# A change to a kernel

A Trainium2 kernel in raw Bass. Each change is traced through the code before it is run; then its result is given, and at the end why.

## The inputs

From the reference program:

~~~python
kernel_name = 'mk_conv_preact_d1_conv_nchw128_r2_c775bd'
_drawn_inputs = setup_inputs
def setup_inputs(seed: int=0):
    np.random.seed(seed)
    _w = jnp.asarray
    def _rec_inputs():
        import jax
        import jax.numpy as jnp
        _gk = jax.random.key(seed)
        x = -0.0002091 + 1 * jax.random.normal(jax.random.fold_in(_gk, 1), (32, 64, 56, 56), jnp.float32)
        return x
    x = _rec_inputs()
    def _L0_conv_setup():
        import jax, jax.numpy as jnp
        import numpy as np
        from jax import lax
        BN_EPS = 1e-05
        W_BITS = 8
        def quantize_weight(w, bits):
            qmax = 2.0 ** (bits - 1) - 1.0
            scale = jnp.max(jnp.abs(w)) / qmax
            wq = jnp.round(w / scale) * scale
            return w + lax.stop_gradient(wq - w)
        def conv3x3(x, w, b):
            y = lax.conv_general_dilated(x, w, window_strides=(1, 1), padding=((1, 1), (1, 1)), dimension_numbers=('NCHW', 'OIHW', 'NCHW'))
            return y + b[None, :, None, None]
        def batchnorm(x, gamma, beta):
            mu = jnp.mean(x, axis=(0, 2, 3), keepdims=True)
            var = jnp.var(x, axis=(0, 2, 3), keepdims=True)
            xhat = (x - mu) * lax.rsqrt(var + BN_EPS)
            return gamma[None, :, None, None] * xhat + beta[None, :, None, None]
        key = jax.random.key(seed)
        ks = jax.random.split(key, 5)
        N, C, H, W = (32, 64, 56, 56)
        x = jax.random.normal(ks[0], (N, C, H, W), dtype=jnp.float32)
        w1 = jax.random.normal(ks[1], (C, C, 3, 3), dtype=jnp.float32) * 0.05
        b1 = jax.random.normal(ks[2], (C,), dtype=jnp.float32) * 0.01
        w2 = jax.random.normal(ks[3], (C, C, 3, 3), dtype=jnp.float32) * 0.05
        b2 = jax.random.normal(ks[4], (C,), dtype=jnp.float32) * 0.01
        return {'x': x, 'w1': w1, 'b1': b1, 'gamma1': jnp.ones((C,), jnp.float32), 'beta1': jnp.zeros((C,), jnp.float32), 'w2': w2, 'b2': b2, 'gamma2': jnp.ones((C,), jnp.float32), 'beta2': jnp.zeros((C,), jnp.float32)}
    _L0_conv_all = _L0_conv_setup()
    _L0_conv_in = {k: v for k, v in _L0_conv_all.items() if k in ('w1', 'b1', 'gamma1', 'beta1', 'w2', 'b2', 'gamma2', 'beta2')}
    del _L0_conv_all
    return {'x': x, 'L0_conv_w1': _L0_conv_in['w1'], 'L0_conv_b1': _L0_conv_in['b1'], 'L0_conv_gamma1': _L0_conv_in['gamma1'], 'L0_conv_beta1': _L0_conv_in['beta1'], 'L0_conv_w2': _L0_conv_in['w2'], 'L0_conv_b2': _L0_conv_in['b2'], 'L0_conv_gamma2': _L0_conv_in['gamma2'], 'L0_conv_beta2': _L0_conv_in['beta2']}
def setup_inputs(seed=0):
    import zlib
    import numpy as np
    out = dict(_drawn_inputs(seed))
    spreads = {'L0_conv_gamma1': (1.0, 0.2),
     'L0_conv_beta1': (0.0, 0.1),
     'L0_conv_gamma2': (1.0, 0.2),
     'L0_conv_beta2': (0.0, 0.1)}
    factors = {}
    for name, (base, spread) in spreads.items():
        noise = np.random.default_rng([zlib.crc32(name.encode()), seed]).standard_normal(out[name].shape)
        drawn = base * np.exp(spread * noise) if base else spread * noise
        out[name] = jnp.asarray(drawn.astype(out[name].dtype))
    for name, factor in factors.items():
        out[name] = (out[name] * factor).astype(out[name].dtype)
    return out
~~~

## The kernel

This version passes the check below. Parts that the changes do not touch are left out, as marked.

~~~python
from contextlib import ExitStack
import concourse.bass as bass
from concourse import mybir
F32 = mybir.dt.float32
F16 = mybir.dt.float16
BF16 = mybir.dt.bfloat16
U32 = mybir.dt.uint32
ALU = mybir.AluOpType
ACT = mybir.ActivationFunctionType
AX = mybir.AxisListType
P = 128
BODY = 4
GN_EPS = 1e-5
BN_EPS = 1e-5
QMAX = 127.0
ROUND = 12582912.0
GN_SCALE = 512.0
BN_SCALE = 64.0
def conv_block_kernel(nc, x, w1, b1, g1, be1, w2, b2, g2, be2, out):
    NIMG, C, H, W = x.shape
    assert C == 64 and H % 2 == 0
    J = H // 2
    KB = J + 1
    WP = W + 2
    PIX = J * W
    ROWS_PER_BANK = 7
    NCH = J // ROWS_PER_BANK
    CH = ROWS_PER_BANK * W
    NPAIR = NCH // 2
    assert J % (2 * ROWS_PER_BANK) == 0 and NIMG % BODY == 0 and CH <= 512
    RES = 20
    SPILL = NIMG - RES
    assert RES % BODY == 0 and SPILL % BODY == 0 and SPILL <= RES - 2 * BODY + BODY
    GRP = 2
    with ExitStack() as ctx:
        def sb(name, shape, dt):
            return ctx.enter_context(nc.sbuf_tensor(name, shape, dt))
        def psum(name, shape, dt):
            return ctx.enter_context(nc.psum_tensor(name, shape, dt))
        def sem(name):
            return ctx.enter_context(nc.semaphore(name))
        y1_spill = nc.dram_tensor("y1_spill", [SPILL, P, PIX], F32, kind="Internal").ap()
        y2_spill = nc.dram_tensor("y2_spill", [SPILL, C, H, W], F32, kind="Internal").ap()
# ... lines 44 to 55 left out
        par = sb("par", [P, 6], F32)
        wstat = sb("wstat", [P, 8], F32)
        qscale = sb("qscale", [P, 2], F32)
        evac_scale = sb("evac_scale", [P, 2], F32)
        pow2 = sb("pow2", [P, 2], F32)
        pabs = sb("pabs", [P, 2], F32)
        gn_tup = sb("gn_tup", [P, 2, 4, 6], F32)
        gn_mv = sb("gn_mv", [P, 2, 2], F32)
        gn_sq = sb("gn_sq", [P, 2], F32)
        gn_g = sb("gn_g", [P, 2, 2], F32)
        gn_var = sb("gn_var", [P, 2], F32)
        gn_sd = sb("gn_sd", [P, 2], F32)
        gn_tmp = sb("gn_tmp", [P, 4, 2], F32)
        gn_s = sb("gn_s", [P, 2], F32)
        gn_b = sb("gn_b", [P, 2], F32)
        gn_s_all = sb("gn_s_all", [P, NIMG], F32)
        gn_b_all = sb("gn_b_all", [P, NIMG], F32)
        skip_s = sb("skip_s", [P, NIMG], F32)
# ... lines 74 to 85 left out
        masks_zeroed = sem("masks_zeroed")
        masks_made = sem("masks_made")
        pads_zeroed = sem("pads_zeroed")
        wprep = sem("wprep")
        absmax_ready = sem("absmax_ready")
        absmax_all = sem("absmax_all")
# ... lines 92 to 98 left out
        gn_moments = sem("gn_moments")
        gn_combined = sem("gn_combined")
        gn_step_b = sem("gn_step_b")
        gn_copied = sem("gn_copied")
        gn_var_ready = sem("gn_var_ready")
        gn_sd_ready = sem("gn_sd_ready")
        gn_coef_ready = sem("gn_coef_ready")
        act_ready = [sem(f"act_ready{n}") for n in (1, 2)]
# ... lines 107 to 114 left out
        bn_sums = [sem(f"bn_sums{n}") for n in (1, 2)]
# ... lines 116 to 129 left out
        def odd_even(ap):
            return ap.rearrange("c (j h) w -> h c j w", h=2)
        def run_slots(eng, start, stop, body):
            n = (stop - start) // BODY
            if n >= 2 and (stop - start) % BODY == 0:
                with eng.Fori(0, n) as it:
                    for k in range(BODY):
                        body(it * BODY + (start + k), start + k)
            else:
                for i in range(start, stop):
                    body(i, i)
        def image_of(q, r):
            return q if r < SPILL else q + SPILL if r < RES else q - RES + SPILL
# ... lines 143 to 145 left out
        def _(sp):
            def load_x(j, r):
                b = r % 4
                if r >= 4:
                    sp.wait_ge(act_ready[0], j - 3)
                src = odd_even(x[j])
                sp.dma_start(xin[0:C, b, 1:KB, :], src[1]).then_inc(x_loaded[b], 16)
                sp.dma_start(xin[C:P, b, 0:J, :], src[0]).then_inc(x_loaded[b], 16)
            for h in range(2):
                sp.dma_start(wraw[0][C * h:C * h + C, :], w1.rearrange("o i a b -> o (i a b)")).then_inc(weights_loaded[0], 16)
            for j in range(3):
                load_x(j, j)
            for col, v in enumerate((b1, g1, be1, b2, g2, be2)):
                for h in range(2):
                    sp.dma_start(par[C * h:C * h + C, col:col + 1], v.rearrange("(c a) -> c a", a=1)).then_inc(params_loaded, 16)
            for h in range(2):
                sp.dma_start(wraw[1][C * h:C * h + C, :], w2.rearrange("o i a b -> o (i a b)")).then_inc(weights_loaded[1], 16)
            for j in range(3, 5):
                load_x(j, j)
            def pass1(i, r):
                if r + 5 < NIMG:
                    load_x(i + 5, r + 5)
                b = r % 2
                sp.wait_ge(pair_evac[0][1], i + 1)
                done = stage_stored[0][b]
                if r < SPILL:
                    for h in range(2):
                        sp.dma_start(y1_spill[i, C * h:C * h + C, :],
                                     stage[C * h:C * h + C, b].rearrange("p j w -> p (j w)")).then_inc(done, 16)
                else:
                    base = (i - SPILL) * KB
                    sp.dma_start(slots_sb[0:C, bass.ds(base + 1, J), :], stage[C:P, b]).then_inc(done, 16)
                    sp.dma_start(slots_sb[C:P, bass.ds(base, J), :], stage[0:C, b]).then_inc(done, 16)
            run_slots(sp, 0, BODY, pass1)
            run_slots(sp, BODY, SPILL, pass1)
# ... lines 181 to 185 left out
            def load_y1(p, r):
                b = r % 4
                base = (p - RES) * KB
                img = p - RES
                sp.dma_start(slots_sb[0:C, bass.ds(base + 1, J), :],
                             y1_spill[img, C:P, :].rearrange("p (j w) -> p j w", w=W)).then_inc(y1_loaded[b], 16)
                sp.dma_start(slots_sb[C:P, bass.ds(base, J), :],
                             y1_spill[img, 0:C, :].rearrange("p (j w) -> p j w", w=W)).then_inc(y1_loaded[b], 16)
            def load_x3(q, r, img):
                b = r % 4
                if r >= 4:
                    sp.wait_ge(out_ready, q - 3)
                src = x[img].rearrange("c (h r) w -> h c r w", h=2)
                for h in range(2):
                    sp.dma_start(xin[C * h:C * h + C, b, 0:J, :], src[h]).then_inc(x3_loaded[b], 16)
            def pass2(i, r):
                if RES <= r + 4 < NIMG:
                    sp.wait_ge(act_ready[1], i + 1)
                    load_y1(i + 4, r + 4)
                b = r % 2
                sp.wait_ge(pair_evac[1][1], i + 1)
                done = stage_stored[1][b]
                if r < SPILL:
                    dst = odd_even(y2_spill[i])
                    for h in range(2):
                        for part in range(2):
                            sp.dma_start(dst[h][:, part * J // 2:(part + 1) * J // 2, :],
                                         stage[C * h:C * h + C, b, part * J // 2:(part + 1) * J // 2]).then_inc(done, 16)
                else:
                    base = (i if r < RES else i - RES) * KB
                    for h in range(2):
                        for part in range(2):
                            sp.dma_start(
                                slots_sb[C * part:C * part + C, bass.ds(base + h, J // 2, 2), :],
                                stage[C * h:C * h + C, b, part * J // 2:(part + 1) * J // 2]).then_inc(done, 16)
            run_slots(sp, 0, SPILL, pass2)
            run_slots(sp, SPILL, RES - BODY, pass2)
            run_slots(sp, RES - BODY, RES, pass2)
            sp.wait_ge(act_ready[0], NIMG)
            for q in range(4):
                load_x3(q, q, q)
# ... lines 227 to 230 left out
            def store_out(q, r):
                sp.wait_ge(out_ready, q + 1)
                dst = out[image_of(q, r)].rearrange("c (h r) w -> h c r w", h=2)
                for h in range(2):
                    sp.dma_start(dst[h], ubuf[r % 4][C * h:C * h + C]).then_inc(out_stored[r % 4], 16)
            def pass3(q, r):
                n, m = q + 4, r + 4
                load_x3(n, m, image_of(n, m))
                if m >= RES:
                    for h in range(2):
                        sp.dma_start(slots_sb[C * h:C * h + C, bass.ds((n - RES) * KB, J), :],
                                     y2_spill[n - RES].rearrange("c (h r) w -> h c r w", h=2)[h]).then_inc(y2_loaded[m % 4], 16)
                store_out(q, r)
# ... lines 244 to 247 left out
            for b in range(4):
                sp.wait_ge(out_stored[b], 8 * NIMG)
        @block.gpsimd
        def _(pool):
            nc.gpsimd.memset(ident[:, :], 0.0).then_inc(masks_zeroed, 1)
            nc.gpsimd.memset(gn_avg[:, :], 0.0).then_inc(masks_zeroed, 1)
            nc.gpsimd.memset(bn_avg[:, :], 0.0).then_inc(masks_zeroed, 1)
            zeroed = 0
            for n in range(2):
                for padding in (wpad[n][:, :, 0:5:4, :], hi[:, n, :, 0:WP:WP - 1], lo[:, n, :, 0:WP:WP - 1],
                                act[0:C, n, 0, :], act[C:P, n, KB - 1, :]):
                    if zeroed:
                        pool.wait_ge(pads_zeroed, zeroed)
                    nc.gpsimd.memset(padding, 0.0).then_inc(pads_zeroed, 1)
                    zeroed += 1
            pool.wait_ge(masks_zeroed, 3)
            made = 0
            def diagonal(m, pattern, base, fill):
                nonlocal made
                if made:
                    pool.wait_ge(masks_made, made)
                nc.gpsimd.affine_select(out=m, in_=m, compare_op=ALU.not_equal, fill=fill, base=base,
                                        pattern=pattern, channel_multiplier=1).then_inc(masks_made, 1)
                made += 1
            diagonal(ident[:, :], [[-1, C]], 0, 1.0)
            for other_half in (0, C, -C):
                for second in range(GRP):
                    diagonal(gn_avg[:, :].rearrange("p (h g e) -> p h g e", h=2, e=GRP),
                             [[-C, 2], [-GRP, C // GRP], [0, GRP]], other_half - second, 0.25)
                diagonal(bn_avg[:, :], [[-1, P]], other_half, 0.5 * BODY / NIMG)
            assert made == 10
            for n in range(2):
                pool.wait_ge(absmax_ready, n + 1)
                nc.gpsimd.partition_all_reduce(wstat[:, n + 2:n + 3], wstat[:, n:n + 1], P,
                                               bass.bass_isa.ReduceOp.max).then_inc(absmax_all, 1)
        @block.scalar
        def _(sc):
            def split_hi(ph, i, r):
                k = r % 2
                sc.wait_ge(act_ready[ph], i + 1)
                if r >= 2:
                    sc.wait_ge(pair_done[ph][1], i - 1)
                nc.scalar.copy(hi[:, k, :, 1:1 + W], act[:, k]).then_inc(hi_ready[ph], 1)
            def normalise(ph, i, r, rows, func, scale, bias):
                k = r % 2
                if r >= 2:
                    sc.wait_ge(lo_ready[ph], i - 1)
                nc.scalar.activation(act[:, k, 1:J, :], rows(0, P, 1, J), func, bias=bias(0, P), scale=scale(0, P))
                nc.scalar.activation(act[C:P, k, 0, :], rows(C, P, 0, 1), func, bias=bias(C, P), scale=scale(C, P))
                nc.scalar.activation(act[0:C, k, J, :], rows(0, C, J, KB), func, bias=bias(0, C),
                                     scale=scale(0, C)).then_inc(act_ready[ph], 1)
            def normalise_x(i, r):
                m = r % 2
                sc.wait_ge(gn_coef_ready, i + 2 - m)
                normalise(0, i, r, lambda a, b, k0, k1: xin[a:b, r % 4, k0:k1, :].rearrange("p k w -> p (k w)") if k1 - k0 == 1 else xin[a:b, r % 4, k0:k1, :],
                          ACT.Identity, lambda a, b: gn_s[a:b, m:m + 1], lambda a, b: gn_b[a:b, m:m + 1])
            def normalise_y1(i, r):
                if r >= RES:
                    sc.wait_ge(y1_loaded[r % 4], i * 8 + (32 - 8 * (r % 4) - 8 * RES))
                else:
                    sc.wait_ge(stage_stored[0][r % 2], (i - r % 2) * 16 + (16 * SPILL + 32))
                base = (i if r < RES else i - RES) * KB
                normalise(1, i, r, lambda a, b, k0, k1: slots_sb[a:b, bass.ds(base + k0, k1 - k0), :],
                          ACT.Relu, lambda a, b: A1[a:b, :], lambda a, b: B1[a:b, :])
            def evacuate(ph, i, r, p):
                b = r % 2
                if p == 0 and r >= 2:
                    sc.wait_ge(stage_stored[ph][b], (i - b) * (16 if ph == 0 else 32))
                    sc.wait_ge(stage_read[ph], i - 1)
                if p == 0 and r < 2 and ph == 1:
                    sc.wait_ge(stage_stored[0][b], 16 * NIMG)
                sc.wait_ge(pair_done[ph][p], i + 1)
                rows = 2 * ROWS_PER_BANK
                nc.scalar.activation(
                    stage[:, b, p * rows:(p + 1) * rows, :].rearrange("q (n j) w -> q n (j w)", n=2),
                    conv_ps[:, 2 * p:2 * p + 2, 0:CH], ACT.Identity, bias=par[:, 3 * ph:3 * ph + 1],
                    scale=evac_scale[:, ph:ph + 1]).then_inc(pair_evac[ph][p], 1)
            def gn_sqrt(i, r):
                sc.wait_ge(gn_var_ready, i + 4)
                nc.scalar.activation(gn_sd[:, :], gn_var[:, :], ACT.Sqrt).then_inc(gn_sd_ready, 2)
            def pass1(i, r):
                if 0 <= r + 1 < NIMG:
                    split_hi(0, i + 1, r + 1)
                if r % 2 == 0 and r + 3 < NIMG:
                    gn_sqrt(i, r)
                if r >= 0:
                    evacuate(0, i, r, 0)
                if r + 2 < NIMG:
                    normalise_x(i + 2, r + 2)
                if r >= 0:
                    evacuate(0, i, r, 1)
            sc.wait_ge(pads_zeroed, 10)
            run_slots(sc, -2, 0, pass1)
            sc.wait_ge(params_loaded, 12 * 16)
            sc.wait_ge(evac_scale_ready, 1)
            run_slots(sc, 0, 2, pass1)
            run_slots(sc, 2, NIMG - 2, pass1)
            run_slots(sc, NIMG - 2, NIMG, pass1)
            def bn_sqrt(ph):
                sc.wait_ge(bn_var_ready[ph], 1)
                nc.scalar.activation(bn_sd[:, ph:ph + 1], bn_w[:, ph, 3:4], ACT.Sqrt).then_inc(bn_sd_ready[ph], 1)
            bn_sqrt(0)
            sc.wait_ge(bn_coef_ready[0], 1)
            sc.wait_ge(evac_scale_ready, 2)
            def pass2(i, r):
                if 0 <= r + 1 < NIMG:
                    split_hi(1, i + 1, r + 1)
                if r >= 0:
                    evacuate(1, i, r, 0)
                if r + 2 < NIMG:
                    normalise_y1(i + 2, r + 2)
                if r >= 0:
                    evacuate(1, i, r, 1)
            run_slots(sc, -2, 2, pass2)
            run_slots(sc, 2, RES - 2, pass2)
            run_slots(sc, RES - 2, NIMG - 2, pass2)
            run_slots(sc, NIMG - 2, NIMG, pass2)
            bn_sqrt(1)
            sc.wait_ge(skip_coef, 2)
            def pass3(q, r):
                if r >= 4:
                    sc.wait_ge(out_stored[r % 4], (q - r % 4) * 8)
                if r >= RES:
                    sc.wait_ge(y2_loaded[r % 4], q * 8 + (32 - 8 * (r % 4) - 8 * RES))
                if r < SPILL:
                    sc.wait_ge(stage_stored[1][r % 2], (q - r % 2) * 32 + (32 * RES + 64))
                if r == 2 or r == 3:
                    sc.wait_ge(stage_stored[1][r % 2], 32 * NIMG)
                base = (q if r < RES else q - RES) * KB
                img = image_of(q, r)
                nc.scalar.activation(ubuf[r % 4], slots_sb[:, bass.ds(base, J), :], ACT.Identity,
                                     bias=skip_b[:, bass.ds(img, 1)], scale=A2).then_inc(u_ready, 1)
            run_slots(sc, 0, BODY, pass3)
            run_slots(sc, BODY, SPILL, pass3)
# ... lines 382 to 384 left out
        def _(dve):
            steps = 0
            def setup_step(ins):
                nonlocal steps
                steps += 1
                ins.then_inc(wprep, 1)
                dve.wait_ge(wprep, steps)
            def weight_absmax(n):
                dve.wait_ge(weights_loaded[n], 32)
                nc.vector.tensor_reduce(wstat[:, n:n + 1], wraw[n][:, :], AX.X, ALU.max,
                                        apply_absolute_value=True).then_inc(absmax_ready, 1)
            def quantise(n):
                dve.wait_ge(absmax_all, n + 1)
                setup_step(nc.vector.tensor_scalar(qscale[:, n:n + 1], wstat[:, n + 2:n + 3], 1.0 / QMAX, None, ALU.mult))
                setup_step(nc.vector.reciprocal(wstat[:, n + 4:n + 5], qscale[:, n:n + 1]))
                setup_step(nc.vector.tensor_scalar(wraw[n][0:C, :], wraw[n][0:C, :], wstat[0:C, n + 4:n + 5], ROUND,
                                                   ALU.mult, ALU.add))
                dve.wait_ge(pads_zeroed, 10)
                nc.vector.tensor_scalar(
                    wpad[n][:, :, 1:4, :].rearrange("o kx ky i -> o i ky kx"),
                    wraw[n][0:C, :].rearrange("o (i ky kx) -> o i ky kx", ky=3, kx=3), ROUND, None,
                    ALU.subtract).then_inc(quantised, 1)
                nc.vector.tensor_scalar(evac_scale[:, n:n + 1], qscale[:, n:n + 1],
                                        1.0 / (GN_SCALE, BN_SCALE)[n], None, ALU.mult).then_inc(evac_scale_ready, 1)
            def power_of_two():
                dve.wait_ge(params_loaded, 12 * 16)
                setup_step(nc.vector.tensor_reduce(pabs[:, 0:1], par[:, 1:3], AX.X, ALU.add, apply_absolute_value=True))
                setup_step(nc.vector.tensor_scalar(pabs[:, 1:2].bitcast(U32), pabs[:, 0:1].bitcast(U32), 0x7F800000, None,
                                                   ALU.bitwise_and))
                setup_step(nc.vector.tensor_scalar(pow2[:, 0:1], pabs[:, 1:2], 2.0 ** -60, None, ALU.max))
                setup_step(nc.vector.reciprocal(pabs[:, 0:1], pow2[:, 0:1]))
                setup_step(nc.vector.tensor_scalar(pow2[:, 1:2], pabs[:, 0:1], BN_SCALE, None, ALU.mult))
            def weight_matrices(n):
                dve.wait_ge(transposed, n + 1)
                if n == 0:
                    nc.vector.tensor_copy(wmat[0][:, :, :, :], wt_ps[0][:, :, :, :]).then_inc(wmat_ready, 1)
                else:
                    nc.vector.tensor_scalar(wmat[1][:, :, :, :], wt_ps[1][:, :, :, :], pow2[:, 0:1], None,
                                            ALU.mult).then_inc(wmat_ready, 1)
            def gn_stats(i, r):
                b, m = r % 4, r % 2
                dve.wait_ge(x_loaded[b], i * 8 + (32 - 8 * b))
                if m == 0 and r >= 2:
                    dve.wait_ge(gn_moments, i)
                third = (J - 1) // 3
                for t in range(3):
                    nc.vector.bn_stats(gn_tup[:, m, t, :], xin[:, b, 1 + t * third:1 + (t + 1) * third, :].rearrange("p k w -> p (k w)"))
                nc.vector.bn_stats(gn_tup[C:P, m, 3, :], xin[C:P, b, 0, :])
                nc.vector.bn_stats(gn_tup[0:C, m, 3, :], xin[0:C, b, J, :]).then_inc(gn_tuples, 1)
            A_STEPS = 2
            def gn_chain_a_waits(i, r):
                dve.wait_ge(gn_tuples, i + 1)
                if r >= 3:
                    dve.wait_ge(gn_combined, i - 1)
            def gn_chain_a(i, r):
                for m in range(2):
                    ins = nc.vector.bn_aggr(gn_mv[:, m, :], gn_tup[:, m].rearrange("p a b -> p (a b)"))
                ins.then_inc(gn_step_a, 1)
                dve.wait_ge(gn_step_a, i)
                nc.vector.tensor_tensor(gn_sq[:, :], gn_mv[:, :, 0], gn_mv[:, :, 0], ALU.mult).then_inc(gn_step_a, 1)
                dve.wait_ge(gn_step_a, i + 1)
                nc.vector.tensor_tensor(gn_mv[:, :, 1], gn_mv[:, :, 1], gn_sq[:, :], ALU.add).then_inc(gn_moments, 2)
            B1_STEPS, B2_STEPS = 3, 7
            def chain(semaphore, base):
                n = 0
                def step(ins):
                    nonlocal n
                    n += 1
                    ins.then_inc(semaphore, 1)
                    dve.wait_ge(semaphore, base + n)
                return step
            def gn_chain_b1(i, r):
                step = chain(gn_step_b, (i + 2) * 5)
                dve.wait_ge(gn_combined, i + 4)
                if r >= 0:
                    dve.wait_ge(act_ready[0], i + 2)
                step(nc.vector.tensor_copy(gn_g[:, :, :].rearrange("p a b -> p (a b)"), stat_ps[:, 0:4]))
                step(nc.vector.tensor_tensor(gn_tmp[:, 0, :], gn_g[:, :, 0], gn_g[:, :, 0], ALU.mult))
                step(nc.vector.tensor_tensor(gn_tmp[:, 1, :], gn_g[:, :, 1], gn_tmp[:, 0, :], ALU.subtract))
                nc.vector.tensor_scalar(gn_var[:, :], gn_tmp[:, 1, :], 0.0, GN_EPS, ALU.max, ALU.add).then_inc(gn_var_ready, 2)
            def gn_chain_b2(i, r):
                step = chain(gn_step_b, (i + 2) * 5 + B1_STEPS)
                dve.wait_ge(gn_sd_ready, i + 4)
                step(nc.vector.reciprocal(gn_tmp[:, 2, :], gn_sd[:, :]))
                step(nc.vector.tensor_tensor(gn_tmp[:, 0, :], gn_tmp[:, 2, :], gn_tmp[:, 2, :], ALU.mult))
                step(nc.vector.tensor_tensor(gn_tmp[:, 1, :], gn_tmp[:, 0, :], gn_var[:, :], ALU.mult))
                step(nc.vector.tensor_scalar(gn_tmp[:, 3, :], gn_tmp[:, 1, :], -0.5 * GN_SCALE, 1.5 * GN_SCALE, ALU.mult, ALU.add))
                step(nc.vector.tensor_tensor(gn_s[:, :], gn_tmp[:, 3, :], gn_tmp[:, 2, :], ALU.mult))
                step(nc.vector.scalar_tensor_tensor(out=gn_b[:, :], in0=gn_g[:, :, 0], scalar=-1.0, in1=gn_s[:, :],
                                                    op0=ALU.mult, op1=ALU.mult))
                step(nc.vector.tensor_copy(gn_s_all[:, bass.ds(i + 2, 2)], gn_s[:, :]))
                nc.vector.tensor_copy(gn_b_all[:, bass.ds(i + 2, 2)], gn_b[:, :]).then_inc(gn_coef_ready, 2)
            def split_lo(ph, i, r):
                k = r % 2
                dve.wait_ge(hi_ready[ph], i + 1)
                nc.vector.tensor_tensor(lo[:, k, :, 1:1 + W], act[:, k], hi[:, k, :, 1:1 + W], ALU.subtract).then_inc(lo_ready[ph], 1)
            def bn_stats(ph, i, r, p):
                dve.wait_ge(pair_evac[ph][p], i + 1)
                if r % BODY == 0 and p == 0 and r >= BODY:
                    dve.wait_ge(bn_sums[ph], i)
                rows = ROWS_PER_BANK
                for c in range(2 * p, 2 * p + 2):
                    ins = nc.vector.bn_stats(bn_tup[:, (r % BODY) * NCH + c, :],
                                             stage[:, r % 2, c * rows:(c + 1) * rows, :].rearrange("q j w -> q (j w)"))
                if p == NPAIR - 1:
                    ins.then_inc(stage_read[ph], 1)
            def bn_accumulate(ph, i, r):
                step = chain(bn_step[ph], i - (BODY - 1) + 1)
                if r >= BODY:
                    dve.wait_ge(bn_sums[ph], i - (BODY - 1))
                dve.wait_ge(stage_read[ph], i + 1)
                nc.vector.memset(bn_sq[:, :], 0.0).then_inc(bn_step[ph], 1)
                step(nc.vector.bn_aggr(bn_mv[:, :], bn_tup[:, :, :].rearrange("p a b -> p (a b)")))
                step(nc.vector.tensor_tensor(bn_sq[:, :], bn_mv[:, 0:1], bn_mv[:, 0:1], ALU.mult))
                step(nc.vector.tensor_tensor(bn_mv[:, 1:2], bn_mv[:, 1:2], bn_sq[:, :], ALU.add))
                nc.vector.tensor_tensor(bn_acc[ph][:, :], bn_acc[ph][:, :], bn_mv[:, :], ALU.add).then_inc(bn_sums[ph], BODY)
            def bn_coefficients(ph):
                step = chain(bn_chain[ph], 0)
                v = lambda c: bn_w[:, ph, c:c + 1]
                gamma, beta = par[:, 3 * ph + 1:3 * ph + 2], par[:, 3 * ph + 2:3 * ph + 3]
                dve.wait_ge(bn_combined[ph], 1)
                step(nc.vector.tensor_copy(bn_w[:, ph, 0:2], stat_ps[:, 0:2]))
                step(nc.vector.tensor_tensor(v(2), v(0), v(0), ALU.mult))
                step(nc.vector.tensor_tensor(v(4), v(1), v(2), ALU.subtract))
                nc.vector.tensor_scalar(v(3), v(4), 0.0, BN_EPS, ALU.max, ALU.add).then_inc(bn_var_ready[ph], 1)
                dve.wait_ge(bn_sd_ready[ph], 1)
                step(nc.vector.reciprocal(v(5), bn_sd[:, ph:ph + 1]))
                step(nc.vector.tensor_tensor(v(6), v(5), v(5), ALU.mult))
                step(nc.vector.tensor_tensor(v(7), v(6), v(3), ALU.mult))
                step(nc.vector.tensor_scalar(v(8), v(7), -0.5, 1.5, ALU.mult, ALU.add))
                step(nc.vector.tensor_tensor(v(9), v(8), v(5), ALU.mult))
                step(nc.vector.tensor_tensor(v(6), v(9), gamma, ALU.mult))
                step(nc.vector.tensor_tensor(v(7), v(0), v(6), ALU.mult))
                step(nc.vector.tensor_tensor(v(8), beta, v(7), ALU.subtract))
                if ph == 0:
                    step(nc.vector.tensor_tensor(v(10), v(6), pow2[:, 1:2], ALU.mult))
                    nc.vector.tensor_tensor(v(11), v(8), pow2[:, 1:2], ALU.mult).then_inc(bn_coef_ready[ph], 1)
                else:
                    step(nc.vector.tensor_copy(v(10), v(6)))
                    nc.vector.tensor_scalar(skip_s[:, :], gn_s_all[:, :], 1.0 / GN_SCALE, None, ALU.mult).then_inc(skip_coef, 1)
                    nc.vector.tensor_scalar(skip_b[:, :], gn_b_all[:, :], 1.0 / GN_SCALE, v(8), ALU.mult, ALU.add).then_inc(skip_coef, 1)
            def pass1(i, r):
                if r % 2 == 0 and r + 3 < NIMG and r >= -2:
                    gn_chain_b1(i, r)
                if r >= -2 and 0 <= r + 1 < NIMG:
                    split_lo(0, i + 1, r + 1)
                if r % 2 == 0 and r + 3 < NIMG and r >= -2:
                    gn_chain_b2(i, r)
                if r + 4 < NIMG:
                    gn_stats(i + 4, r + 4)
                if r % 2 == 1 and r + 4 < NIMG:
                    gn_chain_a_waits(i + 4, r + 4)
                if r >= 0:
                    bn_stats(0, i, r, 0)
                if r % 2 == 1 and r + 4 < NIMG:
                    gn_chain_a(i + 4, r + 4)
                if r >= 0:
                    bn_stats(0, i, r, 1)
                    if r % BODY == BODY - 1:
                        bn_accumulate(0, i, r)
            for n in range(2):
                setup_step(nc.vector.memset(bn_acc[n][:, :], 0.0))
            weight_absmax(0)
            run_slots(dve, -4, -3, pass1)
            quantise(0)
            weight_matrices(0)
            run_slots(dve, -3, 1, pass1)
            weight_absmax(1)
            power_of_two()
            run_slots(dve, 1, 2, pass1)
            quantise(1)
            weight_matrices(1)
            run_slots(dve, 2, BODY, pass1)
            run_slots(dve, BODY, NIMG - BODY, pass1)
            run_slots(dve, NIMG - BODY, NIMG, pass1)
            bn_coefficients(0)
            def pass2(i, r):
                if 0 <= r + 1 < NIMG:
                    split_lo(1, i + 1, r + 1)
                if r >= 0:
                    bn_stats(1, i, r, 0)
                    bn_stats(1, i, r, 1)
                    if r % BODY == BODY - 1:
                        bn_accumulate(1, i, r)
            run_slots(dve, -1, 0, pass2)
            run_slots(dve, 0, BODY, pass2)
            run_slots(dve, BODY, NIMG - BODY, pass2)
            run_slots(dve, NIMG - BODY, NIMG, pass2)
            bn_coefficients(1)
            dve.wait_ge(skip_coef, 2)
            def pass3(q, r):
                img = image_of(q, r)
                u, xs = ubuf[r % 4], xin[:, r % 4, 0:J, :]
                dve.wait_ge(x3_loaded[r % 4], q * 8 + (32 - 8 * (r % 4)))
                dve.wait_ge(u_ready, q + 1)
                nc.vector.scalar_tensor_tensor(out=u, in0=xs, scalar=skip_s[:, bass.ds(img, 1)], in1=u,
                                               op0=ALU.mult, op1=ALU.add).then_inc(sum_ready, 1)
                dve.wait_ge(sum_ready, q + 1)
                nc.vector.scalar_tensor_tensor(out=u, in0=u, scalar=0.0, in1=xs,
                                               op0=ALU.max, op1=ALU.add).then_inc(out_ready, 1)
            run_slots(dve, 0, SPILL, pass3)
            run_slots(dve, SPILL, RES, pass3)
            run_slots(dve, RES, NIMG, pass3)
        @block.tensor
        def _(pe):
            pe.wait_ge(masks_made, 10)
            def weight_transposes(n):
                pe.wait_ge(quantised, n + 1)
                for kx in range(3):
                    for pair, o, ky in ((0, 0, 1), (0, 1, 0), (1, 0, 3), (1, 1, 2)):
                        mm = nc.tensor.transpose(wt_ps[n][:, kx, pair, o * C:(o + 1) * C],
                                                 wpad[n][:, kx, ky:ky + 2, :].rearrange("o a i -> o (a i)"), ident[:, :])
                mm.then_inc(transposed, 1)
            weight_transposes(0)
            def gn_combine(i, r):
                pe.wait_ge(gn_moments, i + 4)
                if r >= 0:
                    pe.wait_ge(gn_var_ready, i + 2)
                nc.tensor.matmul(stat_ps[:, 0:4], gn_avg[:, :], gn_mv[:, :, :].rearrange("p a b -> p (a b)"),
                                 start=True, stop=True).then_inc(gn_combined, 2)
            def conv(ph, i, r):
                k = r % 2
                pe.wait_ge(hi_ready[ph], i + 1)
                pe.wait_ge(lo_ready[ph], i + 1)
                for p in range(NPAIR):
                    if r >= 1:
                        pe.wait_ge(pair_evac[ph][p], i)
                    for kx in range(3):
                        for pair in range(2):
                            for part in (hi, lo):
                                for c in range(2 * p, 2 * p + 2):
                                    k0 = c * ROWS_PER_BANK + pair
                                    first = kx == 0 and pair == 0 and part is hi
                                    last = kx == 2 and pair == 1 and part is lo
                                    mm = nc.tensor.matmul(conv_ps[:, c, 0:CH], wmat[ph][:, kx, pair, :],
                                                          part[:, k, k0:k0 + ROWS_PER_BANK, kx:kx + W],
                                                          start=first, stop=last)
                    mm.then_inc(pair_done[ph][p], 1)
            def pass1(i, r):
                if r % 2 == 0 and r + 3 < NIMG:
                    gn_combine(i, r)
                if r >= 0:
                    conv(0, i, r)
            run_slots(pe, -2, 0, pass1)
            pe.wait_ge(wmat_ready, 1)
            run_slots(pe, 0, 2, pass1)
            weight_transposes(1)
            run_slots(pe, 2, BODY, pass1)
            run_slots(pe, BODY, NIMG - BODY, pass1)
            run_slots(pe, NIMG - BODY, NIMG, pass1)
            def bn_combine(ph):
                pe.wait_ge(bn_sums[ph], NIMG)
                nc.tensor.matmul(stat_ps[:, 0:2], bn_avg[:, :], bn_acc[ph][:, :], start=True, stop=True).then_inc(bn_combined[ph], 1)
            bn_combine(0)
            pe.wait_ge(wmat_ready, 2)
            run_slots(pe, 0, BODY, lambda i, r: conv(1, i, r))
            run_slots(pe, BODY, NIMG, lambda i, r: conv(1, i, r))
            bn_combine(1)
_INS = ['x', 'L0_conv_w1', 'L0_conv_b1', 'L0_conv_gamma1', 'L0_conv_beta1',
        'L0_conv_w2', 'L0_conv_b2', 'L0_conv_gamma2', 'L0_conv_beta2']
def kernel(**inputs):
# ... lines 646 to 651 left out
    for name in _INS:
        a = _np.ascontiguousarray(inputs[name])
        arrays[f"in_{name}_dram"] = a
        args.append(nc.dram_tensor(f"in_{name}_dram", a.shape, _mybir.dt.from_np(a.dtype), kind="ExternalInput").ap())
    shape = inputs["x"].shape
    args.append(nc.dram_tensor("out_0_dram", shape, _mybir.dt.float32, kind="ExternalOutput").ap())
# ... lines 658 to 661 left out
~~~

## The check

Each version is built for the chip and then run in the instruction-level simulator with its race detector on. The run must end, and the outputs must be finite and agree with the reference within bounds. A version can fail by a data race, a semaphore race, a deadlock, NaN or inf, wrong values, a read of memory that it has not written, or a refusal by the build. The simulator fills memory that was never written with NaN and refuses most reads of bytes that still belong to an earlier tile.

## Change 1, to the kernel above

~~~diff
--- before.py
+++ after.py
@@ -59,6 +59,7 @@
         evac_scale = sb("evac_scale", [P, 2], F32)
         pow2 = sb("pow2", [P, 2], F32)
         pabs = sb("pabs", [P, 2], F32)
+        warm = sb("warm", [C, 1], F32)
         gn_tup = sb("gn_tup", [P, 2, 4, 6], F32)
         gn_mv = sb("gn_mv", [P, 2, 2], F32)
         gn_sq = sb("gn_sq", [P, 2], F32)
@@ -160,11 +161,11 @@
                     sp.dma_start(par[C * h:C * h + C, col:col + 1], v.rearrange("(c a) -> c a", a=1)).then_inc(params_loaded, 16)
             for h in range(2):
                 sp.dma_start(wraw[1][C * h:C * h + C, :], w2.rearrange("o i a b -> o (i a b)")).then_inc(weights_loaded[1], 16)
-            for j in range(3, 5):
+            for j in range(3, 6):
                 load_x(j, j)
             def pass1(i, r):
-                if r + 5 < NIMG:
-                    load_x(i + 5, r + 5)
+                if r + 6 < NIMG:
+                    load_x(i + 6, r + 6)
                 b = r % 2
                 sp.wait_ge(pair_evac[0][1], i + 1)
                 done = stage_stored[0][b]
@@ -252,34 +253,44 @@
             nc.gpsimd.memset(ident[:, :], 0.0).then_inc(masks_zeroed, 1)
             nc.gpsimd.memset(gn_avg[:, :], 0.0).then_inc(masks_zeroed, 1)
             nc.gpsimd.memset(bn_avg[:, :], 0.0).then_inc(masks_zeroed, 1)
-            zeroed = 0
-            for n in range(2):
+            made = zeroed = reduced = 0
+            def cores_together():
+                for semaphore, count in ((pads_zeroed, zeroed), (masks_made, made), (absmax_all, reduced)):
+                    if count:
+                        pool.wait_ge(semaphore, count)
+            def zero_padding(n):
+                nonlocal zeroed
                 for padding in (wpad[n][:, :, 0:5:4, :], hi[:, n, :, 0:WP:WP - 1], lo[:, n, :, 0:WP:WP - 1],
                                 act[0:C, n, 0, :], act[C:P, n, KB - 1, :]):
-                    if zeroed:
-                        pool.wait_ge(pads_zeroed, zeroed)
+                    cores_together()
                     nc.gpsimd.memset(padding, 0.0).then_inc(pads_zeroed, 1)
                     zeroed += 1
-            pool.wait_ge(masks_zeroed, 3)
-            made = 0
             def diagonal(m, pattern, base, fill):
                 nonlocal made
-                if made:
-                    pool.wait_ge(masks_made, made)
+                cores_together()
                 nc.gpsimd.affine_select(out=m, in_=m, compare_op=ALU.not_equal, fill=fill, base=base,
                                         pattern=pattern, channel_multiplier=1).then_inc(masks_made, 1)
                 made += 1
+            def largest(n):
+                nonlocal reduced
+                cores_together()
+                pool.wait_ge(absmax_ready, n + 1)
+                nc.gpsimd.partition_all_reduce(wstat[:, n + 2:n + 3], wstat[:, n:n + 1], P,
+                                               bass.bass_isa.ReduceOp.max).then_inc(absmax_all, 1)
+                reduced += 1
+            zero_padding(0)
+            pool.wait_ge(masks_zeroed, 3)
             diagonal(ident[:, :], [[-1, C]], 0, 1.0)
+            largest(0)
             for other_half in (0, C, -C):
                 for second in range(GRP):
                     diagonal(gn_avg[:, :].rearrange("p (h g e) -> p h g e", h=2, e=GRP),
                              [[-C, 2], [-GRP, C // GRP], [0, GRP]], other_half - second, 0.25)
+            zero_padding(1)
+            for other_half in (0, C, -C):
                 diagonal(bn_avg[:, :], [[-1, P]], other_half, 0.5 * BODY / NIMG)
             assert made == 10
-            for n in range(2):
-                pool.wait_ge(absmax_ready, n + 1)
-                nc.gpsimd.partition_all_reduce(wstat[:, n + 2:n + 3], wstat[:, n:n + 1], P,
-                                               bass.bass_isa.ReduceOp.max).then_inc(absmax_all, 1)
+            largest(1)
         @block.scalar
         def _(sc):
             def split_hi(ph, i, r):
@@ -323,25 +334,29 @@
                     conv_ps[:, 2 * p:2 * p + 2, 0:CH], ACT.Identity, bias=par[:, 3 * ph:3 * ph + 1],
                     scale=evac_scale[:, ph:ph + 1]).then_inc(pair_evac[ph][p], 1)
             def gn_sqrt(i, r):
-                sc.wait_ge(gn_var_ready, i + 4)
+                sc.wait_ge(gn_var_ready, i + 5)
                 nc.scalar.activation(gn_sd[:, :], gn_var[:, :], ACT.Sqrt).then_inc(gn_sd_ready, 2)
             def pass1(i, r):
                 if 0 <= r + 1 < NIMG:
                     split_hi(0, i + 1, r + 1)
-                if r % 2 == 0 and r + 3 < NIMG:
+                if 0 <= r + 2 < NIMG:
+                    normalise_x(i + 2, r + 2)
+                if r >= 0:
+                    evacuate(0, i, r, 0)
+                if r % 2 == 1 and r + 4 < NIMG:
                     gn_sqrt(i, r)
                 if r >= 0:
-                    evacuate(0, i, r, 0)
-                if r + 2 < NIMG:
-                    normalise_x(i + 2, r + 2)
-                if r >= 0:
                     evacuate(0, i, r, 1)
+            sc.wait_ge(pads_zeroed, 5)
+            nc.scalar.activation(warm[:, :], act[0:C, 0, 0, 0:1], ACT.Sqrt)
+            run_slots(sc, -3, -1, pass1)
             sc.wait_ge(pads_zeroed, 10)
-            run_slots(sc, -2, 0, pass1)
+            run_slots(sc, -1, 0, pass1)
             sc.wait_ge(params_loaded, 12 * 16)
             sc.wait_ge(evac_scale_ready, 1)
             run_slots(sc, 0, 2, pass1)
-            run_slots(sc, 2, NIMG - 2, pass1)
+            run_slots(sc, 2, NIMG - 2 - BODY, pass1)
+            run_slots(sc, NIMG - 2 - BODY, NIMG - 2, pass1)
             run_slots(sc, NIMG - 2, NIMG, pass1)
             def bn_sqrt(ph):
                 sc.wait_ge(bn_var_ready[ph], 1)
@@ -352,11 +367,10 @@
             def pass2(i, r):
                 if 0 <= r + 1 < NIMG:
                     split_hi(1, i + 1, r + 1)
-                if r >= 0:
-                    evacuate(1, i, r, 0)
                 if r + 2 < NIMG:
                     normalise_y1(i + 2, r + 2)
                 if r >= 0:
+                    evacuate(1, i, r, 0)
                     evacuate(1, i, r, 1)
             run_slots(sc, -2, 2, pass2)
             run_slots(sc, 2, RES - 2, pass2)
@@ -432,11 +446,11 @@
                 nc.vector.bn_stats(gn_tup[C:P, m, 3, :], xin[C:P, b, 0, :])
                 nc.vector.bn_stats(gn_tup[0:C, m, 3, :], xin[0:C, b, J, :]).then_inc(gn_tuples, 1)
             A_STEPS = 2
-            def gn_chain_a_waits(i, r):
+            def gn_chain_a(i, r):
                 dve.wait_ge(gn_tuples, i + 1)
                 if r >= 3:
                     dve.wait_ge(gn_combined, i - 1)
-            def gn_chain_a(i, r):
+                nc.vector.memset(gn_sq[:, :], 0.0)
                 for m in range(2):
                     ins = nc.vector.bn_aggr(gn_mv[:, m, :], gn_tup[:, m].rearrange("p a b -> p (a b)"))
                 ins.then_inc(gn_step_a, 1)
@@ -454,26 +468,27 @@
                     dve.wait_ge(semaphore, base + n)
                 return step
             def gn_chain_b1(i, r):
-                step = chain(gn_step_b, (i + 2) * 5)
-                dve.wait_ge(gn_combined, i + 4)
-                if r >= 0:
-                    dve.wait_ge(act_ready[0], i + 2)
+                step = chain(gn_step_b, (i - 1) * 5)
+                dve.wait_ge(gn_combined, i + 1)
                 step(nc.vector.tensor_copy(gn_g[:, :, :].rearrange("p a b -> p (a b)"), stat_ps[:, 0:4]))
                 step(nc.vector.tensor_tensor(gn_tmp[:, 0, :], gn_g[:, :, 0], gn_g[:, :, 0], ALU.mult))
                 step(nc.vector.tensor_tensor(gn_tmp[:, 1, :], gn_g[:, :, 1], gn_tmp[:, 0, :], ALU.subtract))
                 nc.vector.tensor_scalar(gn_var[:, :], gn_tmp[:, 1, :], 0.0, GN_EPS, ALU.max, ALU.add).then_inc(gn_var_ready, 2)
             def gn_chain_b2(i, r):
-                step = chain(gn_step_b, (i + 2) * 5 + B1_STEPS)
-                dve.wait_ge(gn_sd_ready, i + 4)
+                step = chain(gn_step_b, (i - 1) * 5 + B1_STEPS)
+                dve.wait_ge(gn_sd_ready, i + 1)
                 step(nc.vector.reciprocal(gn_tmp[:, 2, :], gn_sd[:, :]))
                 step(nc.vector.tensor_tensor(gn_tmp[:, 0, :], gn_tmp[:, 2, :], gn_tmp[:, 2, :], ALU.mult))
                 step(nc.vector.tensor_tensor(gn_tmp[:, 1, :], gn_tmp[:, 0, :], gn_var[:, :], ALU.mult))
                 step(nc.vector.tensor_scalar(gn_tmp[:, 3, :], gn_tmp[:, 1, :], -0.5 * GN_SCALE, 1.5 * GN_SCALE, ALU.mult, ALU.add))
+                if r >= 3:
+                    dve.wait_ge(act_ready[0], i - 1)
                 step(nc.vector.tensor_tensor(gn_s[:, :], gn_tmp[:, 3, :], gn_tmp[:, 2, :], ALU.mult))
-                step(nc.vector.scalar_tensor_tensor(out=gn_b[:, :], in0=gn_g[:, :, 0], scalar=-1.0, in1=gn_s[:, :],
-                                                    op0=ALU.mult, op1=ALU.mult))
-                step(nc.vector.tensor_copy(gn_s_all[:, bass.ds(i + 2, 2)], gn_s[:, :]))
-                nc.vector.tensor_copy(gn_b_all[:, bass.ds(i + 2, 2)], gn_b[:, :]).then_inc(gn_coef_ready, 2)
+                nc.vector.scalar_tensor_tensor(out=gn_b[:, :], in0=gn_g[:, :, 0], scalar=-1.0, in1=gn_s[:, :],
+                                               op0=ALU.mult, op1=ALU.mult).then_inc(gn_coef_ready, 2)
+                step(nc.vector.tensor_copy(gn_s_all[:, bass.ds(i - 1, 2)], gn_s[:, :]))
+                dve.wait_ge(gn_coef_ready, i + 1)
+                step(nc.vector.tensor_copy(gn_b_all[:, bass.ds(i - 1, 2)], gn_b[:, :]))
             def split_lo(ph, i, r):
                 k = r % 2
                 dve.wait_ge(hi_ready[ph], i + 1)
@@ -490,8 +505,6 @@
                     ins.then_inc(stage_read[ph], 1)
             def bn_accumulate(ph, i, r):
                 step = chain(bn_step[ph], i - (BODY - 1) + 1)
-                if r >= BODY:
-                    dve.wait_ge(bn_sums[ph], i - (BODY - 1))
                 dve.wait_ge(stage_read[ph], i + 1)
                 nc.vector.memset(bn_sq[:, :], 0.0).then_inc(bn_step[ph], 1)
                 step(nc.vector.bn_aggr(bn_mv[:, :], bn_tup[:, :, :].rearrange("p a b -> p (a b)")))
@@ -523,25 +536,29 @@
                     step(nc.vector.tensor_copy(v(10), v(6)))
                     nc.vector.tensor_scalar(skip_s[:, :], gn_s_all[:, :], 1.0 / GN_SCALE, None, ALU.mult).then_inc(skip_coef, 1)
                     nc.vector.tensor_scalar(skip_b[:, :], gn_b_all[:, :], 1.0 / GN_SCALE, v(8), ALU.mult, ALU.add).then_inc(skip_coef, 1)
+            def lo_and_last_bn(ph, i, r):
+                if r >= 1:
+                    bn_stats(ph, i - 1, r - 1, 1)
+                if 0 <= r + 1 < NIMG:
+                    split_lo(ph, i + 1, r + 1)
+                if r >= 1 and r % BODY == 0:
+                    bn_accumulate(ph, i - 1, r - 1)
             def pass1(i, r):
-                if r % 2 == 0 and r + 3 < NIMG and r >= -2:
-                    gn_chain_b1(i, r)
-                if r >= -2 and 0 <= r + 1 < NIMG:
-                    split_lo(0, i + 1, r + 1)
-                if r % 2 == 0 and r + 3 < NIMG and r >= -2:
-                    gn_chain_b2(i, r)
+                pair_complete = r % 2 == 1 and r + 4 < NIMG
                 if r + 4 < NIMG:
+                    if r < 0:
+                        lo_and_last_bn(0, i, r)
                     gn_stats(i + 4, r + 4)
-                if r % 2 == 1 and r + 4 < NIMG:
-                    gn_chain_a_waits(i + 4, r + 4)
-                if r >= 0:
-                    bn_stats(0, i, r, 0)
-                if r % 2 == 1 and r + 4 < NIMG:
+                if pair_complete:
                     gn_chain_a(i + 4, r + 4)
                 if r >= 0:
-                    bn_stats(0, i, r, 1)
-                    if r % BODY == BODY - 1:
-                        bn_accumulate(0, i, r)
+                    lo_and_last_bn(0, i, r)
+                if pair_complete:
+                    gn_chain_b1(i + 4, r + 4)
+                if 0 <= r < NIMG:
+                    bn_stats(0, i, r, 0)
+                if pair_complete:
+                    gn_chain_b2(i + 4, r + 4)
             for n in range(2):
                 setup_step(nc.vector.memset(bn_acc[n][:, :], 0.0))
             weight_absmax(0)
@@ -556,20 +573,16 @@
             weight_matrices(1)
             run_slots(dve, 2, BODY, pass1)
             run_slots(dve, BODY, NIMG - BODY, pass1)
-            run_slots(dve, NIMG - BODY, NIMG, pass1)
+            run_slots(dve, NIMG - BODY, NIMG + 1, pass1)
             bn_coefficients(0)
             def pass2(i, r):
-                if 0 <= r + 1 < NIMG:
-                    split_lo(1, i + 1, r + 1)
-                if r >= 0:
+                lo_and_last_bn(1, i, r)
+                if 0 <= r < NIMG:
                     bn_stats(1, i, r, 0)
-                    bn_stats(1, i, r, 1)
-                    if r % BODY == BODY - 1:
-                        bn_accumulate(1, i, r)
             run_slots(dve, -1, 0, pass2)
             run_slots(dve, 0, BODY, pass2)
             run_slots(dve, BODY, NIMG - BODY, pass2)
-            run_slots(dve, NIMG - BODY, NIMG, pass2)
+            run_slots(dve, NIMG - BODY, NIMG + 1, pass2)
             bn_coefficients(1)
             dve.wait_ge(skip_coef, 2)
             def pass3(q, r):
@@ -587,7 +600,7 @@
             run_slots(dve, RES, NIMG, pass3)
         @block.tensor
         def _(pe):
-            pe.wait_ge(masks_made, 10)
+            pe.wait_ge(masks_made, 1)
             def weight_transposes(n):
                 pe.wait_ge(quantised, n + 1)
                 for kx in range(3):
@@ -597,12 +610,12 @@
                 mm.then_inc(transposed, 1)
             weight_transposes(0)
             def gn_combine(i, r):
-                pe.wait_ge(gn_moments, i + 4)
-                if r >= 0:
-                    pe.wait_ge(gn_var_ready, i + 2)
+                pe.wait_ge(gn_moments, i + 1)
+                if r >= 3:
+                    pe.wait_ge(gn_var_ready, i - 1)
                 nc.tensor.matmul(stat_ps[:, 0:4], gn_avg[:, :], gn_mv[:, :, :].rearrange("p a b -> p (a b)"),
                                  start=True, stop=True).then_inc(gn_combined, 2)
-            def conv(ph, i, r):
+            def conv(ph, i, r, between=None):
                 k = r % 2
                 pe.wait_ge(hi_ready[ph], i + 1)
                 pe.wait_ge(lo_ready[ph], i + 1)
@@ -620,12 +633,17 @@
                                                           part[:, k, k0:k0 + ROWS_PER_BANK, kx:kx + W],
                                                           start=first, stop=last)
                     mm.then_inc(pair_done[ph][p], 1)
+                    if between and p == 0:
+                        between()
             def pass1(i, r):
-                if r % 2 == 0 and r + 3 < NIMG:
-                    gn_combine(i, r)
-                if r >= 0:
+                if r == 0:
+                    conv(0, i, r, lambda: gn_combine(3, 3))
+                elif r % 2 == 1 and r + 4 < NIMG:
+                    conv(0, i, r, lambda: gn_combine(i + 4, r + 4))
+                else:
                     conv(0, i, r)
-            run_slots(pe, -2, 0, pass1)
+            pe.wait_ge(masks_made, 7)
+            gn_combine(1, 1)
             pe.wait_ge(wmat_ready, 1)
             run_slots(pe, 0, 2, pass1)
             weight_transposes(1)
@@ -633,6 +651,7 @@
             run_slots(pe, BODY, NIMG - BODY, pass1)
             run_slots(pe, NIMG - BODY, NIMG, pass1)
             def bn_combine(ph):
+                pe.wait_ge(masks_made, 10)
                 pe.wait_ge(bn_sums[ph], NIMG)
                 nc.tensor.matmul(stat_ps[:, 0:2], bn_avg[:, :], bn_acc[ph][:, :], start=True, stop=True).then_inc(bn_combined[ph], 1)
             bn_combine(0)
~~~

### Trace

1. The hunks in order.
- `warm` is added, [C,1] F32.
- SP: x loads run six images ahead instead of five.
- Pool: zeroing, masks and reductions are reordered, with `cores_together` waiting on `pads_zeroed`, `masks_made` and `absmax_all`.
- ACT: `gn_sqrt` moves to odd slots, `normalise_x` moves ahead of `evacuate`, a warm Sqrt is added, and the runs are resliced. Pass 2 puts `normalise_y1` ahead of `evacuate` too.
- DVE: `gn_chain_a` gains a memset of `gn_sq`; b1 and b2 are reindexed by the odd image; `gn_coef_ready` is signalled earlier; the `bn_sums` wait leaves `bn_accumulate`; `bn_stats(...,1)` and the accumulation move one slot later; runs end at NIMG+1.
- PE: mask waits become 1, 7 and 10, and `gn_combine` moves between the two pairs of `conv`.

2. `warm`: it adds a few bytes per partition. The total cannot be formed, as lines 44 to 55 are left out. Its source `act[0:C, 0, 0, 0:1]` is the fourth memset of `zero_padding(0)`, and ACT waits `pads_zeroed` ≥ 5. In passes 1 and 2 no later instruction writes that pad row for partitions 0..C, and nothing reads `warm`.

3. SP. `load_x(j)` reuses slot j%4 after `act_ready[0]` ≥ j-3, meaning image j-4 has been normalised. `gn_stats` of that image precedes its coefficients, so both readers are finished. Prologue j=5 waits for 2. In `pass1(0)`, j=6 waits for 3, ahead of storing image 0. Could that block? `normalise_x(2)` sits in ACT slot 0 before `evacuate(0)`, and its coefficients come from images 2 and 3, already loaded. In general load i+6 needs normalise i+2, which is in ACT slot i ahead of evacuate i. The printed Fori 4..12 loads at most 17. Lines 181 to 185 are left out, so the tail split is not visible.

4. Pool. Increments of `pads_zeroed` run 1..5 then 6..10. Masks are ident 1, gn_avg 2..7, bn_avg 8..10. Each instruction first waits for all earlier ones, which is what the Trainium skill's GPSIMD page asks where one Q7 core's output may be used by another. Does `largest(0)` block the pads that `quantise(0)` needs? It needs `absmax_ready` 1, which DVE raises before any slot. `largest(1)` needs 2, raised after DVE slot 0, and everything slot 0 needs precedes it in the Pool stream. PE reads ident after 1, gn_avg after 7 and bn_avg after 10. These agree.

5. ACT before `pads_zeroed` 10: slots -3 and -2 do the first sqrt and `normalise_x(0)`. The latter writes `act[:,0,1:J]`, `act[C:P,0,0]` and `act[0:C,0,J]`, disjoint from the pads. `split_hi(0)` is in slot -1, after the wait for 10.

6. GN counts, pair ending at odd i. `gn_step_a`: i-1 earlier, the second `bn_aggr` gives i, the multiply i+1. `gn_moments` reaches i+1, `gn_combined` i+1, `gn_var_ready` i+1. `gn_sqrt` waits i+5 with its i four smaller: equal. `gn_step_b` takes 3 in b1; in b2 reciprocal, three ops, gn_s, and two copies make 7. Ten per pair, base (i-1)*5: pair 1 has 0, pair 3 has 10, pair 31 has 150. `gn_b` increments `gn_coef_ready` by 2 to i+1, which is what `normalise_x` waits for (images 2 and 3 both want 4).

7. GN buffers. `gn_s` is rewritten after `act_ready[0]` ≥ i-1, the previous pair normalised; its copy was stepped, and so was that of `gn_b`. `gn_b_all` is copied after `gn_coef_ready` ≥ i+1. `gn_g` is rewritten after that same wait of the previous pair. `stat_ps` is rewritten after `gn_var_ready` ≥ i-1, past b1's read. `gn_mv` is rewritten after `gn_combined` ≥ i-1.
The unsignalled `memset(gn_sq)`: is it ordered against the multiply? Two `bn_aggr` follow it and the second's `gn_step_a` is waited on. The Trainium skill's PSUM page calls VectorE's queue strict FIFO, and its VectorE page says the next op does not start until the pipe empties, though one that is not held starts earlier. That page warns of stale same-engine reads without a semaphore; here nothing reads the memset's zeros, two instructions intervene, and the wait follows them. The previous read of `gn_sq` ended before the `gn_combined` wait.

8. Start-up for deadlock. PE: transposes(0), `gn_combine(1,1)`, `wmat_ready`, then `conv(0)` with `gn_combine(3,3)` after its first pair. DVE slot -3 finishes pair 1 with ACT's slot -3 sqrt. DVE slot -1 does `split_lo(0)` first, then gn_stats(3), chain a(3), then b1(3), which waits for `gn_combined` 4. That needs conv 0 pair 0, so `hi_ready` 1 (ACT slot -1) and `lo_ready` 1, already issued, and moments 4 from chain a. Then ACT's sqrt, after `normalise_x(1)`, frees b2, whose wait is `act_ready` 2. The circle stays open. DVE then holds at transposed 2 before slot 2: PE needs conv 1, whose evacuations and pair-5 chain belong to slots 0 and 1.

9. Middle trip, i odd. DVE slot i: gn_stats(i+4), chain a, bn_stats(i-1,1), split_lo(i+1), b1, bn_stats(i,0), b2. PE conv(i) pauses after pair 0 for the moments, which DVE produces without waiting on conv(i). b1 then runs; ACT slot i has evacuated pair 0 before its sqrt, so bn_stats(i,0) and sqrt both proceed, and pair 1 evacuates afterwards. `evacuate(i,0)` needs `stage_read` ≥ i-1, raised by bn_stats(i-2,1) in DVE slot i-1. `normalise_x(i+2)` wants `lo_ready` i+1 from DVE slot i-1, and its pair was complete by then. No cycle.

10. The removed `bn_sums` wait: at slot 4, accumulate(3) makes 4, and bn_stats(4,0) right after waits `bn_sums` ≥ 4. So the next accumulate, at slot 8, is already behind it. `bn_step` base is i-2: i=3 gives 1 (the memset), steps 2..4; i=7 gives 5. `bn_tup` is complete through bn_stats(i-1,1), and `stage_read` is awaited. The last slot, r=32, is in the unrolled 28..33: it does bn_stats(31,1) and accumulate(31), with no split and no bn_stats(32).

11. Loop ends. ACT Fori 2..26 has i+4 ≤ 29; 26..30 is unrolled, r=27 does pair 31, r=29 none. DVE and PE Fori 4..28 reach i+4 = 31. PE's set of pairs is 1, 3, then 5..31, the same as the others.

12. Pass 2. ACT slot i: `normalise_y1(i+2)` wants `lo_ready[1]` i+1, from DVE slot i-1, whose `hi_ready` is ACT slot i-1. For r ≥ RES, y1 of i+2 is loaded by SP slot i-2, behind evacuate(i-3) only. `evacuate(i)` wants stage_read from DVE slot i-1. Reuse of stage after phase 0 is behind `bn_coef_ready`, after bn_stats(0,31,1). It closes.

13. Weighing: no count, order or buffer broke. The riskiest new access is the `gn_s`/`gn_b` rewrite while ACT may still read them, closed by `dve.wait_ge(act_ready[0], i - 1)`; next is the mid-conv combine, closed by `gn_var_ready`. The remaining uncertainty is in the unprinted SP and allocation lines. The forecast is a pass.

Verdict before the run: it passes the check (chance of passing: 89 in 100).

### Result

The version passed the check.

## Why change 1 passed

A near version failed with a data race:

~~~text
RaceCondition: Serialization hazard (Pool instruction with Q7 core 0 writing SBUF partitions 64-79 then Pool instruction with Q7 core 4 writing SBUF partitions 64-79): the earlier instruction is Pool instruction #12 and engine Pool is only synchronized with Pool instructions through #11 when the current instruction issues; two Q7 cores both reading, or both writing, the same 16 SBUF partitions at the same time can corrupt data and hang the Pool engine (seen on trn2 hardware). Make the Pool engine wait for the earlier instruction's completion before it issues the current one.
Earlier instruction:
[cut]
~~~

From that version to this one (the hunks that bear on the fault; 2 others are left out):

~~~diff
--- before.py
+++ after.py
@@ -254,24 +254,29 @@
             nc.gpsimd.memset(gn_avg[:, :], 0.0).then_inc(masks_zeroed, 1)
             nc.gpsimd.memset(bn_avg[:, :], 0.0).then_inc(masks_zeroed, 1)
-            made = zeroed = 0
+            made = zeroed = reduced = 0
+            def cores_together():
+                for semaphore, count in ((pads_zeroed, zeroed), (masks_made, made), (absmax_all, reduced)):
+                    if count:
+                        pool.wait_ge(semaphore, count)
             def zero_padding(n):
                 nonlocal zeroed
                 for padding in (wpad[n][:, :, 0:5:4, :], hi[:, n, :, 0:WP:WP - 1], lo[:, n, :, 0:WP:WP - 1],
                                 act[0:C, n, 0, :], act[C:P, n, KB - 1, :]):
-                    if zeroed:
-                        pool.wait_ge(pads_zeroed, zeroed)
+                    cores_together()
                     nc.gpsimd.memset(padding, 0.0).then_inc(pads_zeroed, 1)
                     zeroed += 1
             def diagonal(m, pattern, base, fill):
                 nonlocal made
-                if made:
-                    pool.wait_ge(masks_made, made)
+                cores_together()
                 nc.gpsimd.affine_select(out=m, in_=m, compare_op=ALU.not_equal, fill=fill, base=base,
                                         pattern=pattern, channel_multiplier=1).then_inc(masks_made, 1)
                 made += 1
             def largest(n):
+                nonlocal reduced
+                cores_together()
                 pool.wait_ge(absmax_ready, n + 1)
                 nc.gpsimd.partition_all_reduce(wstat[:, n + 2:n + 3], wstat[:, n:n + 1], P,
                                                bass.bass_isa.ReduceOp.max).then_inc(absmax_all, 1)
+                reduced += 1
             zero_padding(0)
             pool.wait_ge(masks_zeroed, 3)
~~~

The place most easily broken is Pool's reordered setup. A memset of `act[C:P, n, KB - 1, :]` starts at partition 64, so its Q7 core 0 writes 64-79. A Pool instruction on all 128 partitions from start 0 writes 64-79 with core 4. By the message, on trn2 hardware two cores writing the same 16 partitions together can corrupt data and hang Pool. By the Trainium skill's GPSIMD page, consecutive Pool instructions are no barrier between cores.

In the near version each helper waited on one semaphore only. `largest(0)` waited on `absmax_ready`, which says nothing about `pads_zeroed`. The message's earlier instruction, core 0 on 64-79, must be such a pad memset. Its instruction #12 is the memset ending `zero_padding(0)`: the one ending `zero_padding(1)` comes after #12 by any count. The next Pool instruction on all 128 partitions is the reduction in `largest(0)`, though the message cuts off before naming it. Now `cores_together()` waits on `pads_zeroed`, `masks_made` and `absmax_all` first.

In the kernel before the change, `pool.wait_ge(masks_made, made)` before the first `gn_avg` mask likely protected: `ident` (seemingly 64 partitions, declaration unprinted) ran on the same cores after the pad memset.

The trace in hindsight. The forecast was right. Step 4 decided it, through the counts 5 and 10, 1, 7 and 10, but it weighed one core reading another's output, not two cores writing the same partitions.

False in step 4: "Each instruction first waits for all earlier ones". The `zero_padding(0)` memsets never wait on `masks_zeroed`; the pad at partition 64 is safe because the awaited `hi` memset, on all cores, follows `bn_avg`'s memset.

False in step 12: "behind evacuate(i-3) only". The load also waits `act_ready[1]` ≥ i-1.

Step 3 left the SP tail to left-out lines, and step 2 the space total; the pass settles both for this check.

To carry over. When Pool instructions with different start partitions are reordered, check for each neighbouring pair that a wait covers the earlier one's completion, even where they touch different tensors, if two cores could write the same 16 partitions.
